# A change to a kernel

A Trainium2 kernel in raw Bass. Each change is traced through the code before it is run; then its result is given, and at the end why.

## The inputs

The reference program's inputs, by name, type and shape:

~~~text
L0_attn_x: float32 [2, 2048, 256]
L0_attn_W_kv: float32 [256, 64]
L0_attn_g_kv: float32 [64]
L0_attn_W_kdec: float32 [64, 256]
L0_attn_W_vdec: float32 [64, 256]
L0_attn_W_q: float32 [256, 128]
L0_attn_W_qdec: float32 [128, 256]
L0_attn_W_krope: float32 [256, 512]
L0_attn_W_qrope: float32 [128, 512]
L0_attn_W_o: float32 [256, 256]
L0_ffn_w_gate: int32 [768, 256]
L0_ffn_w_up: int32 [768, 256]
L0_ffn_w_down: int32 [256, 768]
~~~

## The kernel

This version passes the check below. Parts that the changes do not touch are left out, as marked.

~~~python
from contextlib import ExitStack
import concourse.bass as bass
from concourse import mybir
F32 = mybir.dt.float32
F32R = mybir.dt.float32r
BF16 = mybir.dt.bfloat16
I32 = mybir.dt.int32
ALU = mybir.AluOpType
ACT = mybir.ActivationFunctionType
AX = mybir.AxisListType
P = 128
B, T, C = 2, 2048, 256
TPB = T // P
NT = B * TPB
H, HD, RD = 16, 16, 32
QD = HD + RD
SL = 64
G = 4
NG = H // G
QB = 512
NQ = T // QB
HID = 768
SCALE = 1.0 / 127.0
LN_EPS = 1e-5
RMS_EPS = 1e-6
SM = float(QD) ** -0.5
VW = 17
class Engine:
    def __init__(self, sem):
        self.sem = sem
        self.count = 0
        self.seen = {}
        self.todo = []
    def wait(self, *tokens):
        flat = [t for tok in tokens if tok is not None for t in (tok if isinstance(tok[0], tuple) else (tok,))]
        for tok in flat:
            sem, value = tok
            if self.seen.get(id(sem), 0) < value:
                self.seen[id(sem)] = value
                self.todo.append(lambda e, s=sem, v=value: e.wait_ge(s, v))
    def op(self, fn, *tokens, inc=True):
        self.wait(*tokens)
        if inc:
            self.count += 1
            self.todo.append(lambda e: fn(e).then_inc(self.sem, 1))
        else:
            self.todo.append(fn)
        return (self.sem, self.count)
    def dma(self, out, in_, done, *tokens):
        self.wait(*tokens)
        sem, n = done
        n[0] += 16
        self.todo.append(lambda e: e.dma_start(out, in_).then_inc(sem, 16))
        return (sem, n[0])
    def run(self, e):
        for f in self.todo:
            f(e)
def build(nc, x, W_kv, g_kv, W_kdec, W_vdec, W_q, W_qdec, W_krope, W_qrope, W_o, wgT, wuT, wdT, cosd, sind, identd,
          maskd, qs, ks, aos, out):
    with ExitStack() as ctx:
        def sem(name):
            return ctx.enter_context(nc.semaphore(name))
        def dsem(name):
            return (sem(name), [0])
        pe, act, dve, pool, sp = (Engine(sem("s_" + n)) for n in ("pe", "act", "dve", "pool", "sp"))
        def sb(c, name, shape, dt=F32):
            return c.enter_context(nc.sbuf_tensor(name, shape, dt))
        ps = ctx.enter_context(nc.psum_tensor("ps", [P, 8, 512], F32))
        ident = sb(ctx, "ident", [P, P])
        identb = sb(ctx, "identb", [P, P], BF16)
        maskb = sb(ctx, "maskb", [P, P], BF16)
        negh = sb(ctx, "negh", [P, 1])
        attn = ExitStack()
        V = sb(attn, "V", [P, NT, H, VW])
        d_c = dsem("d_c")
        ident_in = sp.dma(ident[:, :], identd, d_c)
        ident_in = sp.dma(maskb[:, :], maskd, d_c)
        identb_ok = act.op(lambda e: e.activation(identb[:, :], ident[:, :], ACT.Copy), ident_in)
        negh_ok = pool.op(lambda e: e.memset(negh[:, :], -0.5))
        vone_ok = pool.op(lambda e: e.memset(V[:, :, :, HD:VW], 1.0))
        def rsqrt(dst, src, ready):
            return pool.op(lambda e: e.tensor_tensor(dst, src, negh[:, :], ALU.pow), ready, negh_ok)
        def pe_split(dst, terms, *tokens):
            pairs = [(x, y) for ah, al, bh, bl in terms for x, y in ((ah, bh), (ah, bl), (al, bh))]
            for i, (x, y) in enumerate(pairs):
                done = pe.op(lambda e, i=i, x=x, y=y: e.matmul(dst, x, y, start=i == 0, stop=i == len(pairs) - 1),
                             *tokens, inc=i == len(pairs) - 1)
            return done
        def phase1():
            c = ExitStack()
            WX = sb(c, "WX", [P, 2, 704])
            WKV = sb(c, "WKV", [64, 512])
            WQ = sb(c, "WQ", [P, 768])
# ... lines 94 to 96 left out
            gk = sb(c, "gk", [64, 1])
            cos = sb(c, "cos", [P, TPB, RD])
            sin = sb(c, "sin", [P, TPB, RD])
            NB = 3
            xs = sb(c, "xs", [P, 4, C])
            xn = sb(c, "xn", [P, NB, C])
            st = sb(c, "st", [P, NB, 16])
            xTh = sb(c, "xTh", [P, NB, 2, P], F32R)
            xTl = sb(c, "xTl", [P, NB, 2, P], F32R)
            kq = sb(c, "kq", [P, NB, 192])
# ... lines 107 to 109 left out
            t1 = sb(c, "t1", [P, 2, 2, 512])
            t2 = sb(c, "t2", [P, 2, 2, 512])
            qt = sb(c, "qt", [P, NB, H, SL])
            kt = sb(c, "kt", [P, NB, H, SL])
# ... lines 114 to 132 left out
            gap_ok = None
            for n in range(NB):
                pool.op(lambda e, n=n: e.memset(qt[:, n, :, QD:SL], 0.0))
                pool.op(lambda e, n=n: e.memset(kt[:, n, :, QD:QD + 1], 1.0))
                gap_ok = pool.op(lambda e, n=n: e.memset(kt[:, n, :, QD + 1:SL], 0.0))
            dx = [dsem(f"d_x{i}") for i in range(4)]
            dq = [dsem(f"d_q{i}") for i in range(NB)]
            free = {}
            def tile(t):
                n = t % NB
                b3 = t % 2
                x_in = sp.dma(xs[:, t % 4, :], x[t * P:(t + 1) * P, :], dx[t % 4], free.get(("xs", t % 4)))
                yield
                s = st[:, n, :]
                a = dve.op(lambda e: e.bn_stats(s[:, 0:6], xs[:, t % 4, :]), x_in, free.get(("st", n)))
                a = dve.op(lambda e: e.bn_aggr(s[:, 6:8], s[:, 0:6]), a)
                a = dve.op(lambda e: e.tensor_scalar(s[:, 8:9], s[:, 7:8], LN_EPS, None, ALU.add), a)
                r = rsqrt(s[:, 9:10], s[:, 8:9], a)
                yield
                xn_ok = dve.op(lambda e: e.tensor_scalar(xn[:, n, :], xs[:, t % 4, :], s[:, 6:7], s[:, 9:10],
                                                         ALU.subtract, ALU.mult), r, free.get(("xn", n)))
                free[("xs", t % 4)] = xn_ok
                for k in range(2):
                    tr = pe.op(lambda e, k=k: e.transpose(ps[:, 0, k * P:(k + 1) * P],
                                                          xn[:, n, k * P:(k + 1) * P], ident[:, :]),
                               xn_ok, ident_in, free.get("b0"), inc=k == 1)
                free[("xn", n)] = tr
                xh = act.op(lambda e: e.activation(xTh[:, n, :, :].rearrange("p k t -> p (k t)"), ps[:, 0, 0:256],
                                                   ACT.Copy), tr, free.get(("xT", n)))
# ... lines 162 to 178 left out
                a = dve.op(lambda e: e.tensor_scalar(s[:, 11:12], s[:, 10:11], 1.0 / 64.0, RMS_EPS,
                                                     ALU.mult, ALU.add), kq_ok)
                r = rsqrt(s[:, 12:13], s[:, 11:12], a)
                yield
                kvn = dve.op(lambda e: e.tensor_scalar(kq[:, n, 0:64], kq[:, n, 0:64], s[:, 12:13], None, ALU.mult),
                             r, kq_ok)
                free[("st", n)] = kvn
                pe.op(lambda e: e.transpose(ps[:, 1, P:2 * P], kq[:, n, 64:192], ident[:, :]), kq_ok, free.get("b1"),
                      inc=False)
                tr = pe.op(lambda e: e.transpose(ps[0:64, 1, 0:P], kq[:, n, 0:64], ident[:, :]), kvn)
                free[("kq", n)] = tr
                qh = act.op(lambda e: e.activation(kqTh[:, n, 1, :], ps[:, 1, P:2 * P], ACT.Copy),
                            tr, free.get(("kqT", n)))
                kvh = act.op(lambda e: e.activation(kqTh[0:64, n, 0, :], ps[0:64, 1, 0:P], ACT.Copy,
# ... lines 193 to 213 left out
                free["b4"] = v_ok
                qc = act.op(lambda e: e.activation(qt[:, n, :, RD:QD],
                                                   ps[:, 5, 0:256].rearrange("p (h d) -> p h d", h=H), ACT.Copy), p_qd)
                free["b5"] = qc
                done = []
                for j, (bank, ready, dst) in enumerate(((kr, pk, kt), (6, p_qr, qt))):
                    y = ps[:, bank, :].rearrange("p (h d) -> p h d", h=H)
                    u1 = t1[:, b3, j, :].rearrange("p (h d) -> p h d", h=H)
                    u2 = t2[:, b3, j, :].rearrange("p (h d) -> p h d", h=H)
                    cb = cos[:, t % TPB, :].unsqueeze(1).to_broadcast([P, H, RD])
                    sa = sin[:, t % TPB, 0:16].unsqueeze(1).to_broadcast([P, H, 16])
                    sc = sin[:, t % TPB, 16:32].unsqueeze(1).to_broadcast([P, H, 16])
                    dve.op(lambda e, u1=u1, y=y, cb=cb: e.tensor_tensor(u1, y, cb, ALU.mult),
                           ready, w_in, free.get(("t", b3, j)), inc=False)
                    dve.op(lambda e, u2=u2, y=y, sa=sa: e.tensor_tensor(u2[:, :, 0:16], y[:, :, 16:32], sa, ALU.mult),
                           inc=False)
                    a = dve.op(lambda e, u2=u2, y=y, sc=sc: e.tensor_tensor(u2[:, :, 16:32], y[:, :, 0:16], sc,
                                                                            ALU.mult))
                    free[("b", kr) if j == 0 else "b6"] = a
                    a = pool.op(lambda e, dst=dst, u1=u1, u2=u2: e.tensor_tensor(dst[:, n, :, 0:RD], u1, u2, ALU.add),
                                a, free.get(("kqt", n)))
                    free[("t", b3, j)] = a
                    done.append(a)
                yield
                sp.dma(ks[t * P:(t + 1) * P, :], kt[:, n, :, :].rearrange("p h d -> p (h d)"), dq[n], done[0], kc)
                free[("kqt", n)] = sp.dma(qs[t * P:(t + 1) * P, :], qt[:, n, :, :].rearrange("p h d -> p (h d)"),
                                          dq[n], done[1], qc)
                stored[t] = free[("kqt", n)]
            staggered([tile(t) for t in range(NT)])
            return c
        stored = {}
        def staggered(gens):
            live = []
            gens = list(gens)
            while gens or live:
                if gens:
                    live.append(gens.pop(0))
                for g in list(live):
                    if next(g, "end") == "end":
                        live.remove(g)
        def barrier():
            toks = [(e.sem, e.count) for e in (pe, act, dve, pool)]
            for e in (pe, act, dve, pool, sp):
                e.wait(*toks)
        c = phase1()
        c.close()
        barrier()
        for e in (pe, act, dve, pool, sp):
            e.wait(*stored.values())
        def phase2():
            c = ExitStack()
            NS = 4
            KT = sb(c, "KT", [P, 2, G, T], F32R)
            QA = sb(c, "QA", [P, NS, G, QB], F32R)
            QL = sb(c, "QL", [P, NS, 2, QB], F32R)
            tk = sb(c, "tk", [P, 2, 4, G * SL])
            tq = sb(c, "tq", [P, 2, 4, G * SL])
            Pt = sb(c, "Pt", [P, 4, 2, QB])
            mx = sb(c, "mx", [P, 2, 4, G, 4])
            nm = sb(c, "nm", [P, 2, 4 * G])
            nmT = sb(c, "nmT", [4 * G, 2, P], F32R)
            Os = sb(c, "Os", [P, 2, QB])
            rc = sb(c, "rc", [P, 2, 4, G])
            ao = sb(c, "ao", [P, 2, 4, G * HD])
            dk = [dsem(f"d_k{i}") for i in range(2)]
            dm = [dsem(f"d_m{i}") for i in range(2)]
            da = [dsem(f"d_a{i}") for i in range(2)]
            free = {}
            units = [(b, g, q) for b in range(B) for g in range(NG) for q in range(NQ)]
            NU = len(units)
# ... lines 284 to 286 left out
            def aux():
                ring[0] += 1
                bank = 5 + ring[0] % 3
                return bank, free.get(("ax", bank))
            def load(u):
                b, g, q = units[u]
                rows = slice((b * NQ + q) * QB, (b * NQ + q + 1) * QB)
                for w, (dst, src) in enumerate(((tk, ks), (tq, qs))):
                    loaded[u] = sp.dma(dst[:, u % 2, :, :], src[rows, g * G * SL:(g + 1) * G * SL]
                                       .rearrange("(t p) n -> p t n", p=P), dk[u % 2], free.get(("t", u % 2)))
            def prep(u):
                b, g, q = units[u]
                s, gs = u % NS, (b * NG + g) % 2
                cols = slice(q * QB, (q + 1) * QB)
                for hp in range(2):
                    for w, src in ((0, tk), (1, tq)):
# ... lines 303 to 319 left out
                        else:
# ... lines 321 to 329 left out
                            qready[u] = (dup, lo)
                        free[("ax", bank)] = (lo, dup) if w else (lo,)
                        yield 3
                if u + 1 < NU:
                    load(u + 1)
                for r in range(4):
                    for h in range(G):
                        for ch in range(q + 1):
                            bank, bank_free = aux()
                            n = QB if ch < q else (r + 1) * P
                            nn = max(n, 256)
                            mm = pe.op(lambda e, h=h, bank=bank, ch=ch, nn=nn, r=r: e.matmul(
# ... lines 342 to 370 left out
            def scores(u, kt, hp, slot):
                b, g, q = units[u]
                s, gs = u % NS, (b * NG + g) % 2
                c0 = max(0, kt - 4 * q) * P
                m0 = min(c0, QB - 256)
                for hh in range(2):
                    h = 2 * hp + hh
                    own = slice(64 * hh, 64 * hh + 64)
                    pe.op(lambda e, h=h: e.matmul(
                        ps[:, h, m0:QB], KT[:, gs, h, kt * P:(kt + 1) * P], QA[:, s, h, m0:QB],
                        start=True, stop=False),
                        mready[u], qready[u], kready[(b, g, q)], free.get(("S", hp)), inc=False)
                    mm = pe.op(lambda e, h=h, own=own: e.matmul(
                        ps[:, h, m0:QB], KT[own, gs, h, kt * P:(kt + 1) * P], QL[own, s, hp, m0:QB],
                        start=False, stop=True), inc=hh == 1)
                    if hh == 0:
                        slot()
                i = (2 * kt + hp) % 4
                ex = act.op(lambda e, i=i: e.activation(Pt[:, i, :, c0:QB], ps[:, 2 * hp:2 * hp + 2, c0:QB],
                                                        ACT.Exp, scale=SM), mm, free.get(("P", i)))
                free[("S", hp)] = ex
                if kt >= 4 * q:
                    ex = pool.op(lambda e, i=i: e.affine_select(
                        out=Pt[:, i, :, c0:c0 + P], in_=Pt[:, i, :, c0:c0 + P], compare_op=ALU.is_ge, fill=0.0,
                        base=0, pattern=[[0, 2], [1, P]], channel_multiplier=-1), ex)
                slot()
                return ex
            def values(u, kt, ready):
                b, g, q = units[u]
                c0 = max(0, kt - 4 * q) * P
                t = b * TPB + kt
                for hp in range(2):
                    i = (2 * kt + hp) % 4
                    for hh in range(2):
                        j = 2 * hp + hh
                        mm = pe.op(lambda e, i=i, hh=hh, j=j: e.matmul(
                            ps[32 * j:32 * j + VW, 4, c0:QB], V[:, t, g * G + j, :], Pt[:, i, hh, c0:QB],
                            start=kt == 0, stop=kt == 4 * q + 3, tile_position=(0, 32 * j)),
                            ready[0], ready[1], free.get("O"), inc=hh == 1)
                    free[("P", i)] = mm
                return mm
            def main(u, slot):
# ... lines 413 to 415 left out
                for kt in range(nk):
                    ready = [scores(u, kt, hp, slot) for hp in range(2)]
                    if pend:
                        last = values(u, kt - 1, pend)
                        slot()
                    pend = ready
                slot()
                last = values(u, nk - 1, pend)
                free[("Q", u % NS)] = last
                if q == NQ - 1:
                    free[("KT", (b * NG + g) % 2)] = last
                o_ok = dve.op(lambda e: e.tensor_copy(Os[:, u % 2, :], ps[:, 4, :]), last, free.get(("Os", u % 2)))
                free["O"] = o_ok
                return o_ok
            def finish(u, o_ok):
                b, g, q = units[u]
                bank, bank_free = aux()
                for r in range(4):
                    tr = pe.op(lambda e, r=r: e.transpose(ps[:, bank, r * P:(r + 1) * P],
                                                          Os[:, u % 2, r * P:(r + 1) * P], ident[:, :]),
                               o_ok, bank_free, inc=r == 3)
                free[("Os", u % 2)] = tr
                y = ps[:, bank, :].rearrange("p (n d) -> p n d", d=32)
                a = dve.op(lambda e: e.reciprocal(rc[:, u % 2, :, :].rearrange("p r h -> p (r h)"), y[:, :, HD]), tr)
                a = dve.op(lambda e: e.tensor_tensor(
                    ao[:, u % 2, :, :].rearrange("p r (h d) -> p (r h) d", h=G), y[:, :, 0:HD],
                    rc[:, u % 2, :, :].rearrange("p r h -> p (r h)").unsqueeze(2).to_broadcast([P, 4 * G, HD]),
                    ALU.mult), a, free.get(("ao", u % 2)))
                free[("ax", bank)] = a
                rows = slice((b * NQ + q) * QB, (b * NQ + q + 1) * QB)
                free[("ao", u % 2)] = sp.dma(
                    aos[rows, g * G * HD:(g + 1) * G * HD].rearrange("(r p) n -> p r n", p=P),
                    ao[:, u % 2, :, :], da[u % 2], a)
            state = {"main": 0, "prep": 0}
            def background():
                for u in range(NU):
                    while state["main"] < u - NS + 1 or (u >= 2 * NQ and state["main"] < u // NQ * NQ - NQ):
                        yield None
                    for cost in prep(u):
                        yield cost
                    state["prep"] = u + 1
            bg = background()
            load(0)
            bg_cost = [0.0]
            def advance():
                got = next(bg, None)
                if got is not None:
                    bg_cost[0] += got
                return got is not None
            AHEAD = 2
            while state["prep"] < AHEAD:
                if not advance():
                    break
            pergroup = sum(12 + 16 * (q + 1) + 3 for q in range(NQ))
            mainslots = [0]
            slots_group = sum(5 * (4 * q + 4) for q in range(NQ))
            bg_base = bg_cost[0]
            prev = []
            def slot():
                mainslots[0] += 1
                while bg_cost[0] - bg_base < mainslots[0] * pergroup / slots_group * 1.02:
                    if not advance():
                        break
                if prev and prev[0][2] == 0:
                    u, o_ok, _ = prev.pop(0)
                    finish(u, o_ok)
                elif prev:
                    prev[0][2] -= 1
# ... lines 484 to 492 left out
            for e in (sp, act):
                e.wait(free[("ao", 0)], free[("ao", 1)])
            return c
        c = phase2()
        c.close()
        attn.close()
        barrier()
        def phase3():
            c = ExitStack()
            wi = sb(c, "wi", [P, 3, 1536], I32)
            WOf = sb(c, "WOf", [P, 2 * C])
            wf = sb(c, "wf", [P, 1536])
            WH = sb(c, "WH", [P, 3, 1536], F32R)
            WL = sb(c, "WL", [P, 3, 1536], F32R)
            WOh, WOl = sb(c, "WOh", [P, 2 * C], F32R), sb(c, "WOl", [P, 2 * C], F32R)
            WGU = [[w[:, j, :].rearrange("p (k n) -> p k n", k=2) for j in range(2)] for w in (WH, WL)]
            WD = [w[:, 2, :].rearrange("p (k n) -> p k n", k=6) for w in (WH, WL)]
            WO = [w[:, :].rearrange("p (k n) -> p k n", k=2) for w in (WOh, WOl)]
# ... lines 511 to 517 left out
            sg = sb(c, "sg", [P, 3, QB])
            hf = sb(c, "hf", [P, 3, QB])
            hTh, hTl = sb(c, "hTh", [P, 2, 6, QB], F32R), sb(c, "hTl", [P, 2, 6, QB], F32R)
            ot = sb(c, "ot", [P, 4, C])
            d1 = dsem("d_w1")
            d2 = [dsem(f"d_w2{i}") for i in range(3)]
            wo_in = sp.dma(WOf[:, :].rearrange("p (k n) -> p k n", k=2), W_o.rearrange("(k p) n -> p k n", p=P), d1)
            w_in = [sp.dma(wi[:, j, :].rearrange("p (k n) -> p k n", k=(2, 2, 6)[j]),
                           src.rearrange("(k p) n -> p k n", p=P), d2[j]) for j, src in enumerate((wgT, wuT, wdT))]
            a = act.op(lambda e: e.activation(WOh[:, :], WOf[:, :], ACT.Copy), wo_in)
            wo_ok = dve.op(lambda e: e.tensor_tensor(WOl[:, :], WOf[:, :], WOh[:, :].bitcast(F32), ALU.subtract), a)
            w_ok = [None] * 3
            def weights(j, before):
                a = dve.op(lambda e: e.tensor_copy(wf[:, :], wi[:, j, :]), w_in[j], before)
                a = act.op(lambda e: e.activation(WH[:, j, :], wf[:, :], ACT.Copy), a)
                w_ok[j] = dve.op(lambda e: e.tensor_tensor(WL[:, j, :], wf[:, :], WH[:, j, :].bitcast(F32),
                                                           ALU.subtract), a)
                return w_ok[j]
            dx = [dsem(f"d_y{i}") for i in range(8)]
            do = [dsem(f"d_o{i}") for i in range(4)]
            free = {}
            outs = []
# ... lines 540 to 583 left out
            def ffn(blk):
                bb = blk % 2
                for m in range(6):
                    cols = slice(m * P, (m + 1) * P)
                    for w in range(2):
                        bank = 2 + w + 2 * (m % 2)
                        mm = pe_split(ps[:, bank, :], [(WGU[0][w][:, k, cols], WGU[1][w][:, k, cols],
                                                        yTh[:, bb, k, :], yTl[:, bb, k, :]) for k in range(2)],
                                      yready[4 * blk + 3], w_ok[w], free.get(("b", bank)))
                        if w == 0:
                            sg_ok = act.op(lambda e, bank=bank, m=m: e.activation(sg[:, m % 3, :], ps[:, bank, :],
                                                                                  ACT.Silu, scale=SCALE),
                                           mm, free.get(("sg", m % 3)))
                            free[("b", bank)] = sg_ok
                        else:
                            h_ok = dve.op(lambda e, bank=bank, m=m: e.scalar_tensor_tensor(
                                out=hf[:, m % 3, :], in0=ps[:, bank, :], scalar=SCALE, in1=sg[:, m % 3, :],
                                op0=ALU.mult, op1=ALU.mult), mm, sg_ok, free.get(("hf", m % 3)))
                            free[("b", bank)] = free[("sg", m % 3)] = h_ok
                            a = act.op(lambda e, m=m: e.activation(hTh[:, bb, m, :], hf[:, m % 3, :], ACT.Copy), h_ok,
                                       free.get(("hT", bb)))
                            h_lo = pool.op(lambda e, m=m: e.tensor_tensor(
                                hTl[:, bb, m, :], hf[:, m % 3, :], hTh[:, bb, m, :].bitcast(F32), ALU.subtract), a,
                                free.get(("hT", bb)))
                            free[("hf", m % 3)] = h_lo
                    yield
                free[("yT", bb)] = mm
                hready[blk] = h_lo
            hready = {}
            def down(blk):
                bb = blk % 2
                for r in range(4):
                    t = 4 * blk + r
                    rows = slice(r * P, (r + 1) * P)
                    mm = pe_split(ps[:, 6, 0:C], [(hTh[:, bb, m, rows], hTl[:, bb, m, rows], WD[0][:, m, :],
                                                   WD[1][:, m, :]) for m in range(6)], hready[blk], w_ok[2],
                                  free.get("b6"))
                    free[("hT", bb)] = mm
                    o = dve.op(lambda e, r=r, t=t: e.scalar_tensor_tensor(
                        out=ot[:, r, :], in0=ps[:, 6, 0:C], scalar=SCALE, in1=x2[:, t % 12, :], op0=ALU.mult,
                        op1=ALU.add), mm, free.get(("ot", r)))
                    free["b6"] = free[("x2", t % 12)] = o
                    free[("ot", r)] = sp.dma(out[t * P:(t + 1) * P, :], ot[:, r, :], do[r], o)
                    outs.append(free[("ot", r)])
                    yield
            NBK = NT // 4
            live = []
            queue = [attn_out(t) for t in range(NT)]
            def stage(limit):
                if queue and NT - len(queue) < limit:
                    g = queue.pop(0)
                    live.append(g)
                for g in list(live):
                    if next(g, "end") == "end":
                        live.remove(g)
            stage(4)
            stage(4)
            a = weights(0, None)
            stage(4)
            a = weights(1, a)
            while live or NT - len(queue) < 4:
                stage(4)
            weights(2, a)
            for blk in range(NBK + 1):
                main = list_of(ffn(blk) if blk < NBK else iter(()), down(blk - 1) if blk else iter(()))
                for g in main:
                    next(g, None)
                    if blk + 1 < NBK:
                        stage(4 * blk + 8)
                while live and blk + 1 < NBK:
                    stage(4 * blk + 8)
            sp.wait(*outs)
            return c
        def list_of(a, b):
            return [a, b, a, b, a, a, b, a, b, a, a, b]
# ... lines 659 to 665 left out
            def _(e, eng=eng):
                eng.run(e)
def kernel(**inputs):
# ... lines 669 to 675 left out
    cos = np.cos(emb).astype(np.float32)
    sin = np.sin(emb).astype(np.float32)
    sin = np.concatenate([-sin[:, 0:RD // 2], sin[:, RD // 2:RD]], -1)
# ... lines 679 to 691 left out
    for name, arr in arrays.items():
        feeds[name + "_dram"] = arr
        args.append(nc.dram_tensor(name + "_dram", arr.shape, mybir.dt.from_np(arr.dtype), kind="ExternalInput").ap())
    qs = nc.dram_tensor("q_scratch", (B * T, H * SL), F32, kind="Internal").ap()
    ks = nc.dram_tensor("k_scratch", (B * T, H * SL), F32, kind="Internal").ap()
    aos = nc.dram_tensor("a_scratch", (B * T, C), F32, kind="Internal").ap()
    o = nc.dram_tensor("out_dram", (B * T, C), F32, kind="ExternalOutput").ap()
# ... lines 699 to 702 left out
~~~

## The check

Each version is built for the chip and then run in the instruction-level simulator with its race detector on. The run must end, and the outputs must be finite and agree with the reference within bounds. A version can fail by a data race, a semaphore race, a deadlock, NaN or inf, wrong values, a read of memory that it has not written, or a refusal by the build. The simulator fills memory that was never written with NaN and refuses most reads of bytes that still belong to an earlier tile. The race detector takes semaphore waits and drains, with what follows from them, as order. Queue order serves between TensorE's matmuls and transposes, except in the row-tile case below; on another engine it does not order a compute instruction's write after an earlier compute instruction's read, whatever the distance. It also counts as data races, when nothing orders them, two engines on one PSUM bank and 32-partition quadrant, reads included; two matmuls from different row tiles of one tiling mode into one bank and quadrant; and two Pool instructions in which different Q7 cores both read or both write the same 16 partitions, the cores being counted from each operand's start partition. A wait on an engine's compute instruction covers its earlier compute instructions. Most reads of SBUF or PSUM bytes last written under another tensor's name are refused, padding included.

## Change 1, to the kernel above

~~~diff
--- before.py
+++ after.py
@@ -31,6 +31,8 @@
         self.count = 0
         self.seen = {}
         self.todo = []
+        self.only = set()
+        self.fork = None
     def wait(self, *tokens):
         flat = [t for tok in tokens if tok is not None for t in (tok if isinstance(tok[0], tuple) else (tok,))]
         for tok in flat:
@@ -38,8 +40,12 @@
             if self.seen.get(id(sem), 0) < value:
                 self.seen[id(sem)] = value
                 self.todo.append(lambda e, s=sem, v=value: e.wait_ge(s, v))
-    def op(self, fn, *tokens, inc=True):
+    def op(self, fn, *tokens, inc=True, only=False):
         self.wait(*tokens)
+        if only:
+            self.todo.append(fn)
+            self.only.add(len(self.todo) - 1)
+            return (self.sem, self.count)
         if inc:
             self.count += 1
             self.todo.append(lambda e: fn(e).then_inc(self.sem, 1))
@@ -53,8 +59,18 @@
         self.todo.append(lambda e: e.dma_start(out, in_).then_inc(sem, 16))
         return (sem, n[0])
     def run(self, e):
-        for f in self.todo:
+        at, flag = self.fork or (len(self.todo), None)
+        for f in self.todo[:at]:
             f(e)
+        if self.fork:
+            value = e.value_load(flag, min_val=0, max_val=1)
+            with e.If(value):
+                for f in self.todo[at:]:
+                    f(e)
+            with e.Else():
+                for i, f in enumerate(self.todo[at:]):
+                    if at + i not in self.only:
+                        f(e)
 def build(nc, x, W_kv, g_kv, W_kdec, W_vdec, W_q, W_qdec, W_krope, W_qrope, W_o, wgT, wuT, wdT, cosd, sind, identd,
           maskd, qs, ks, aos, out):
     with ExitStack() as ctx:
@@ -70,6 +86,9 @@
         identb = sb(ctx, "identb", [P, P], BF16)
         maskb = sb(ctx, "maskb", [P, P], BF16)
         negh = sb(ctx, "negh", [P, 1])
+        flag = sb(ctx, "flag", [1, 1], I32)
+        WH = sb(ctx, "WH", [P, 3, 1536], F32R)
+        WL = sb(ctx, "WL", [P, 3, 1536], F32R)
         attn = ExitStack()
         V = sb(attn, "V", [P, NT, H, VW])
         d_c = dsem("d_c")
@@ -80,11 +99,14 @@
         vone_ok = pool.op(lambda e: e.memset(V[:, :, :, HD:VW], 1.0))
         def rsqrt(dst, src, ready):
             return pool.op(lambda e: e.tensor_tensor(dst, src, negh[:, :], ALU.pow), ready, negh_ok)
-        def pe_split(dst, terms, *tokens):
-            pairs = [(x, y) for ah, al, bh, bl in terms for x, y in ((ah, bh), (ah, bl), (al, bh))]
-            for i, (x, y) in enumerate(pairs):
+        def pe_split(dst, terms, *tokens, low=None):
+            hh = [(ah, bh, False) for ah, al, bh, bl in terms]
+            la = [(al, bh, low == "a") for ah, al, bh, bl in terms]
+            lb = [(ah, bl, low == "b") for ah, al, bh, bl in terms]
+            pairs = hh + (la + lb if low == "a" else lb + la)
+            for i, (x, y, only) in enumerate(pairs):
                 done = pe.op(lambda e, i=i, x=x, y=y: e.matmul(dst, x, y, start=i == 0, stop=i == len(pairs) - 1),
-                             *tokens, inc=i == len(pairs) - 1)
+                             *tokens, inc=i == len(pairs) - 1, only=only)
             return done
         def phase1():
             c = ExitStack()
@@ -97,7 +119,7 @@
             gk = sb(c, "gk", [64, 1])
             cos = sb(c, "cos", [P, TPB, RD])
             sin = sb(c, "sin", [P, TPB, RD])
-            NB = 3
+            NB = 5
             xs = sb(c, "xs", [P, 4, C])
             xn = sb(c, "xn", [P, NB, C])
             st = sb(c, "st", [P, NB, 16])
@@ -135,6 +157,30 @@
                 pool.op(lambda e, n=n: e.memset(qt[:, n, :, QD:SL], 0.0))
                 pool.op(lambda e, n=n: e.memset(kt[:, n, :, QD:QD + 1], 1.0))
                 gap_ok = pool.op(lambda e, n=n: e.memset(kt[:, n, :, QD + 1:SL], 0.0))
+            wi = sb(c, "wi", [P, 1536], I32)
+            wm = sb(c, "wm", [P, 4])
+            dwi = dsem("d_wi")
+            def ffn_weights():
+                a = None
+                for j, src in enumerate((wgT, wuT, wdT)):
+                    w = sp.dma(wi[:, :].rearrange("p (k n) -> p k n", k=(2, 2, 6)[j]),
+                               src.rearrange("(k p) n -> p k n", p=P), dwi, a)
+                    yield
+                    yield
+                    a = act.op(lambda e, j=j: e.activation(WH[:, j, :], wi[:, :], ACT.Copy), w)
+                    a = dve.op(lambda e, j=j: e.tensor_tensor(WL[:, j, :], wi[:, :], WH[:, j, :].bitcast(F32),
+                                                              ALU.subtract), a)
+                    yield
+                b_ = dve.op(lambda e: e.tensor_reduce(wm[:, 0:1], WL[:, :, :].bitcast(F32)
+                                                      .rearrange("p j n -> p (j n)"), AX.X, ALU.max,
+                                                      apply_absolute_value=True), a)
+                yield
+                tr = pe.op(lambda e: e.transpose(ps[0:1, 1, 256:384], wm[:, 0:1], ident[:, :]), b_, ident_in,
+                           free.get("b1"))
+                a = dve.op(lambda e: e.tensor_reduce(wm[0:1, 1:2], ps[0:1, 1, 256:384], AX.X, ALU.max), tr)
+                free["b1"] = a
+                flag_ok.append(dve.op(lambda e: e.tensor_scalar(flag[:, :], wm[0:1, 1:2], 0.0, None, ALU.is_gt), a))
+                yield
             dx = [dsem(f"d_x{i}") for i in range(4)]
             dq = [dsem(f"d_q{i}") for i in range(NB)]
             free = {}
@@ -149,9 +195,12 @@
                 a = dve.op(lambda e: e.tensor_scalar(s[:, 8:9], s[:, 7:8], LN_EPS, None, ALU.add), a)
                 r = rsqrt(s[:, 9:10], s[:, 8:9], a)
                 yield
-                xn_ok = dve.op(lambda e: e.tensor_scalar(xn[:, n, :], xs[:, t % 4, :], s[:, 6:7], s[:, 9:10],
-                                                         ALU.subtract, ALU.mult), r, free.get(("xn", n)))
+                a = dve.op(lambda e: e.scalar_tensor_tensor(out=s[:, 13:14], in0=s[:, 6:7], scalar=-1.0,
+                                                            in1=s[:, 9:10], op0=ALU.mult, op1=ALU.mult), r)
+                xn_ok = act.op(lambda e: e.activation(xn[:, n, :], xs[:, t % 4, :], ACT.Identity, bias=s[:, 13:14],
+                                                      scale=s[:, 9:10]), a, free.get(("xn", n)))
                 free[("xs", t % 4)] = xn_ok
+                yield
                 for k in range(2):
                     tr = pe.op(lambda e, k=k: e.transpose(ps[:, 0, k * P:(k + 1) * P],
                                                           xn[:, n, k * P:(k + 1) * P], ident[:, :]),
@@ -183,6 +232,7 @@
                 kvn = dve.op(lambda e: e.tensor_scalar(kq[:, n, 0:64], kq[:, n, 0:64], s[:, 12:13], None, ALU.mult),
                              r, kq_ok)
                 free[("st", n)] = kvn
+                yield
                 pe.op(lambda e: e.transpose(ps[:, 1, P:2 * P], kq[:, n, 64:192], ident[:, :]), kq_ok, free.get("b1"),
                       inc=False)
                 tr = pe.op(lambda e: e.transpose(ps[0:64, 1, 0:P], kq[:, n, 0:64], ident[:, :]), kvn)
@@ -239,9 +289,12 @@
                 free[("kqt", n)] = sp.dma(qs[t * P:(t + 1) * P, :], qt[:, n, :, :].rearrange("p h d -> p (h d)"),
                                           dq[n], done[1], qc)
                 stored[t] = free[("kqt", n)]
-            staggered([tile(t) for t in range(NT)])
+            gens = [tile(t) for t in range(NT)]
+            gens.insert(NT // 2, ffn_weights())
+            staggered(gens)
             return c
         stored = {}
+        flag_ok = []
         def staggered(gens):
             live = []
             gens = list(gens)
@@ -272,7 +325,7 @@
             mx = sb(c, "mx", [P, 2, 4, G, 4])
             nm = sb(c, "nm", [P, 2, 4 * G])
             nmT = sb(c, "nmT", [4 * G, 2, P], F32R)
-            Os = sb(c, "Os", [P, 2, QB])
+            Os = sb(c, "Os", [P, QB])
             rc = sb(c, "rc", [P, 2, 4, G])
             ao = sb(c, "ao", [P, 2, 4, G * HD])
             dk = [dsem(f"d_k{i}") for i in range(2)]
@@ -294,7 +347,7 @@
                 for w, (dst, src) in enumerate(((tk, ks), (tq, qs))):
                     loaded[u] = sp.dma(dst[:, u % 2, :, :], src[rows, g * G * SL:(g + 1) * G * SL]
                                        .rearrange("(t p) n -> p t n", p=P), dk[u % 2], free.get(("t", u % 2)))
-            def prep(u):
+            def turn(u):
                 b, g, q = units[u]
                 s, gs = u % NS, (b * NG + g) % 2
                 cols = slice(q * QB, (q + 1) * QB)
@@ -332,6 +385,9 @@
                         yield 3
                 if u + 1 < NU:
                     load(u + 1)
+            def maxima(u):
+                b, g, q = units[u]
+                s, gs = u % NS, (b * NG + g) % 2
                 for r in range(4):
                     for h in range(G):
                         for ch in range(q + 1):
@@ -384,7 +440,7 @@
                         ps[:, h, m0:QB], KT[own, gs, h, kt * P:(kt + 1) * P], QL[own, s, hp, m0:QB],
                         start=False, stop=True), inc=hh == 1)
                     if hh == 0:
-                        slot()
+                        slot((QB - m0) / QB)
                 i = (2 * kt + hp) % 4
                 ex = act.op(lambda e, i=i: e.activation(Pt[:, i, :, c0:QB], ps[:, 2 * hp:2 * hp + 2, c0:QB],
                                                         ACT.Exp, scale=SM), mm, free.get(("P", i)))
@@ -393,7 +449,7 @@
                     ex = pool.op(lambda e, i=i: e.affine_select(
                         out=Pt[:, i, :, c0:c0 + P], in_=Pt[:, i, :, c0:c0 + P], compare_op=ALU.is_ge, fill=0.0,
                         base=0, pattern=[[0, 2], [1, P]], channel_multiplier=-1), ex)
-                slot()
+                slot((QB - m0) / QB)
                 return ex
             def values(u, kt, ready):
                 b, g, q = units[u]
@@ -417,14 +473,14 @@
                     ready = [scores(u, kt, hp, slot) for hp in range(2)]
                     if pend:
                         last = values(u, kt - 1, pend)
-                        slot()
+                        slot(1.0)
                     pend = ready
-                slot()
+                slot(1.0)
                 last = values(u, nk - 1, pend)
                 free[("Q", u % NS)] = last
                 if q == NQ - 1:
                     free[("KT", (b * NG + g) % 2)] = last
-                o_ok = dve.op(lambda e: e.tensor_copy(Os[:, u % 2, :], ps[:, 4, :]), last, free.get(("Os", u % 2)))
+                o_ok = dve.op(lambda e: e.tensor_copy(Os[:, :], ps[:, 4, :]), last, free.get("Os"))
                 free["O"] = o_ok
                 return o_ok
             def finish(u, o_ok):
@@ -432,9 +488,9 @@
                 bank, bank_free = aux()
                 for r in range(4):
                     tr = pe.op(lambda e, r=r: e.transpose(ps[:, bank, r * P:(r + 1) * P],
-                                                          Os[:, u % 2, r * P:(r + 1) * P], ident[:, :]),
+                                                          Os[:, r * P:(r + 1) * P], ident[:, :]),
                                o_ok, bank_free, inc=r == 3)
-                free[("Os", u % 2)] = tr
+                free["Os"] = tr
                 y = ps[:, bank, :].rearrange("p (n d) -> p n d", d=32)
                 a = dve.op(lambda e: e.reciprocal(rc[:, u % 2, :, :].rearrange("p r h -> p (r h)"), y[:, :, HD]), tr)
                 a = dve.op(lambda e: e.tensor_tensor(
@@ -447,12 +503,16 @@
                     aos[rows, g * G * HD:(g + 1) * G * HD].rearrange("(r p) n -> p r n", p=P),
                     ao[:, u % 2, :, :], da[u % 2], a)
             state = {"main": 0, "prep": 0}
+            def may_turn(u):
+                return state["main"] >= u - NS + 1 and (u < 2 * NQ or state["main"] >= u // NQ * NQ - NQ)
             def background():
+                yield from turn(0)
                 for u in range(NU):
-                    while state["main"] < u - NS + 1 or (u >= 2 * NQ and state["main"] < u // NQ * NQ - NQ):
-                        yield None
-                    for cost in prep(u):
-                        yield cost
+                    if u + 1 < NU:
+                        while not may_turn(u + 1):
+                            yield None
+                        yield from turn(u + 1)
+                    yield from maxima(u)
                     state["prep"] = u + 1
             bg = background()
             load(0)
@@ -462,18 +522,20 @@
                 if got is not None:
                     bg_cost[0] += got
                 return got is not None
-            AHEAD = 2
-            while state["prep"] < AHEAD:
-                if not advance():
-                    break
-            pergroup = sum(12 + 16 * (q + 1) + 3 for q in range(NQ))
-            mainslots = [0]
-            slots_group = sum(5 * (4 * q + 4) for q in range(NQ))
-            bg_base = bg_cost[0]
+            while state["prep"] < 1:
+                advance()
+            base = bg_cost[0]
+            group_cost = sum(12 + 16 * (q + 1) + 3 for q in range(NQ))
+            group_main = sum(5 * 4 * q + 4 * (1 + 0.75 + 0.5 + 0.5) + 4 for q in range(NQ))
+            LEAD = 0.48
+            done = [0.0]
+            def target():
+                m = done[0] / group_main
+                return base + group_cost * (m + LEAD * min(1.0, m / 0.6))
             prev = []
-            def slot():
-                mainslots[0] += 1
-                while bg_cost[0] - bg_base < mainslots[0] * pergroup / slots_group * 1.02:
+            def slot(weight):
+                done[0] += weight
+                while bg_cost[0] < target():
                     if not advance():
                         break
                 if prev and prev[0][2] == 0:
@@ -499,11 +561,9 @@
         barrier()
         def phase3():
             c = ExitStack()
-            wi = sb(c, "wi", [P, 3, 1536], I32)
+            pe.wait(flag_ok[0])
+            pe.fork = (len(pe.todo), flag[0:1, 0:1])
             WOf = sb(c, "WOf", [P, 2 * C])
-            wf = sb(c, "wf", [P, 1536])
-            WH = sb(c, "WH", [P, 3, 1536], F32R)
-            WL = sb(c, "WL", [P, 3, 1536], F32R)
             WOh, WOl = sb(c, "WOh", [P, 2 * C], F32R), sb(c, "WOl", [P, 2 * C], F32R)
             WGU = [[w[:, j, :].rearrange("p (k n) -> p k n", k=2) for j in range(2)] for w in (WH, WL)]
             WD = [w[:, 2, :].rearrange("p (k n) -> p k n", k=6) for w in (WH, WL)]
@@ -520,19 +580,9 @@
             hTh, hTl = sb(c, "hTh", [P, 2, 6, QB], F32R), sb(c, "hTl", [P, 2, 6, QB], F32R)
             ot = sb(c, "ot", [P, 4, C])
             d1 = dsem("d_w1")
-            d2 = [dsem(f"d_w2{i}") for i in range(3)]
             wo_in = sp.dma(WOf[:, :].rearrange("p (k n) -> p k n", k=2), W_o.rearrange("(k p) n -> p k n", p=P), d1)
-            w_in = [sp.dma(wi[:, j, :].rearrange("p (k n) -> p k n", k=(2, 2, 6)[j]),
-                           src.rearrange("(k p) n -> p k n", p=P), d2[j]) for j, src in enumerate((wgT, wuT, wdT))]
             a = act.op(lambda e: e.activation(WOh[:, :], WOf[:, :], ACT.Copy), wo_in)
             wo_ok = dve.op(lambda e: e.tensor_tensor(WOl[:, :], WOf[:, :], WOh[:, :].bitcast(F32), ALU.subtract), a)
-            w_ok = [None] * 3
-            def weights(j, before):
-                a = dve.op(lambda e: e.tensor_copy(wf[:, :], wi[:, j, :]), w_in[j], before)
-                a = act.op(lambda e: e.activation(WH[:, j, :], wf[:, :], ACT.Copy), a)
-                w_ok[j] = dve.op(lambda e: e.tensor_tensor(WL[:, j, :], wf[:, :], WH[:, j, :].bitcast(F32),
-                                                           ALU.subtract), a)
-                return w_ok[j]
             dx = [dsem(f"d_y{i}") for i in range(8)]
             do = [dsem(f"d_o{i}") for i in range(4)]
             free = {}
@@ -589,7 +639,7 @@
                         bank = 2 + w + 2 * (m % 2)
                         mm = pe_split(ps[:, bank, :], [(WGU[0][w][:, k, cols], WGU[1][w][:, k, cols],
                                                         yTh[:, bb, k, :], yTl[:, bb, k, :]) for k in range(2)],
-                                      yready[4 * blk + 3], w_ok[w], free.get(("b", bank)))
+                                      yready[4 * blk + 3], free.get(("b", bank)), low="a")
                         if w == 0:
                             sg_ok = act.op(lambda e, bank=bank, m=m: e.activation(sg[:, m % 3, :], ps[:, bank, :],
                                                                                   ACT.Silu, scale=SCALE),
@@ -616,8 +666,8 @@
                     t = 4 * blk + r
                     rows = slice(r * P, (r + 1) * P)
                     mm = pe_split(ps[:, 6, 0:C], [(hTh[:, bb, m, rows], hTl[:, bb, m, rows], WD[0][:, m, :],
-                                                   WD[1][:, m, :]) for m in range(6)], hready[blk], w_ok[2],
-                                  free.get("b6"))
+                                                   WD[1][:, m, :]) for m in range(6)], hready[blk], free.get("b6"),
+                                  low="b")
                     free[("hT", bb)] = mm
                     o = dve.op(lambda e, r=r, t=t: e.scalar_tensor_tensor(
                         out=ot[:, r, :], in0=ps[:, 6, 0:C], scalar=SCALE, in1=x2[:, t % 12, :], op0=ALU.mult,
@@ -636,14 +686,8 @@
                 for g in list(live):
                     if next(g, "end") == "end":
                         live.remove(g)
-            stage(4)
-            stage(4)
-            a = weights(0, None)
-            stage(4)
-            a = weights(1, a)
             while live or NT - len(queue) < 4:
                 stage(4)
-            weights(2, a)
             for blk in range(NBK + 1):
                 main = list_of(ffn(blk) if blk < NBK else iter(()), down(blk - 1) if blk else iter(()))
                 for g in main:
~~~

### Trace

1. Hunks in order.
   - `Engine`: adds `only`, `fork`, and an If/Else in `run`.
   - Top level: `flag`, `WH` and `WL` (2 × 18432 bytes) become permanent.
   - `pe_split`: pairs reordered, with low terms optionally marked `only`.
   - Phase 1: `NB` 3 to 5, `wi`, `wm`, semaphore `d_wi`, and `ffn_weights` using PSUM bank 1 columns 256:384. `xn` moves to ACT through `s[:, 13:14]`, with two more yields.
   - Phase 2: `Os` loses a buffer, `prep` splits into `turn` and `maxima`, and `slot` takes a weight.
   - Phase 3: weight conversion and `w_ok` go, and PE forks on `flag`.

2. Do both PE branches post the same semaphore counts? An `only` operation returns before `self.count += 1` and posts nothing. In `ffn` there are two terms, giving hh, hh, la, la, lb, lb. Index 0 (start) is hh, and index 5 (stop and increment) is lb, not `only`. In `down` there are six terms and 18 pairs: hh 0–5, lb 6–11 (`only`), la 12–17. Stop and increment sit on 17. Else keeps start, stop and increment.
   - Waits are appended by `self.wait(*tokens)` before the index is recorded with `self.only.add(len(self.todo) - 1)`, so only the matmul is dropped. Counts agree.

3. Is dropping right numerically? Else runs when flag is 0, meaning max |WL| is 0. In `ffn`, al is `WGU[1]`, the low weights; in `down`, bl is `WD[1]`. The dropped products are zero exactly when flag is 0. With `low=None` nothing is marked, and only the addition order changes. Both branches therefore agree.

4. Who writes `flag` before PE loads it? The DVE `is_gt` writes int32 0 or 1, inside `min_val=0, max_val=1`. `pe.wait(flag_ok[0])` precedes `pe.fork`, and the phase barriers already made PE wait on DVE. The load is ordered.

5. `ffn_weights` by hand.
   - j=0: DMA into `wi` raises `d_wi` to 16; ACT waits and writes `WH[:,0]`; DVE waits for ACT and writes `WL[:,0]`.
   - j=1: the DMA carries `a`, the DVE subtract, so both readers of `wi` are done; value 32. j=2: the same, 48. Only one DMA is ever in flight on this semaphore.
   - The shapes k=2,2,6 each cover 1536 elements.
   - The reduce reads all of `WL` after the last subtract, through its own semaphore wait. The PE transpose takes `wm[:, 0:1]`, 128 by 1, into one partition. DVE then writes a different column of `wm`.
   - Every byte read has a writer under the same name. int32 input is read with conversion and ACT output goes to SBUF.

6. Does bank 1 collide with a tile's use? The transpose waits `free.get("b1")`, the DVE read waits `tr`, and `free["b1"] = a` is set without a yield between. The next tile transpose carries `free.get("b1")`. Whether a tile yields between its bank 1 transposes and its own `free["b1"]` is in left-out lines. Transposes accumulate nothing here, so the bits do not matter.

7. Is the moved `xn` ordered? `s[:, 13:14]` is written by DVE after `r`, ACT waits on that, and the write carries `free.get(("xn", n))`.
   - `free[("xs", t % 4)]` is now the ACT token. `bn_stats` finished earlier along the same chain, so the next DMA is covered.
   - The next `bn_stats` in slot n waits `kvn`, which follows kq, the transposes and `xn_ok`, so ACT's reads of `s` are covered too.

8. Are `free` entries set before they are looked up, with more stages? Older generators run first in a round, and slot n returns five tiles later. `st` is taken at stage 2 and released at the `kvn` stage. The two yields push that release later, and `NB = 5` raises the allowed lag from 3 to 5. `xs` is taken at stage 1 and released at stage 3, within its ring of 4. The inserted generator only delays tile 16 onward. Pads of `qt` and `kt` are set for n 0 to 4.

9. `Os` single buffer. Unit u's copy carries `free.get("Os")`, and `finish(u-1)` sets it to its last transpose. The shortest unit (q=0) issues 20 slots, and a queued finish fires after its countdown, whose start value is left out. PE reads therefore finish before the overwrite once finish has been emitted.

10. `turn`/`maxima`. Start: `turn(0)`, `turn(1)` (main 0 ≥ -2), `maxima(0)`, prep=1, so the first loop ends.
    - Middle, u+1=8: needs main ≥ 5 and main ≥ 4, so group 0's KT half is finished with. Last: u+1=NU is skipped.
    - For main(u), `turn(u+1)` needs main ≥ u-2, already true. No emission loop is stuck.
    - QA slot u%4 is reused after main(u-4), with the same `free[("Q", …)]`. `load(u+2)` into the slot of u follows `turn(u)`.

11. Space, phase 2: KT 65536, QA 32768, QL 16384, tk and tq 16384, Pt 16384, mx/nm/nmT 1664, Os 2048, rc 128, ao 2048 make 153344. V 34816, WH and WL 36864, and constants about 1032 bring 226056 bytes.
    - The Trainium skill's SBUF page gives 229376 active, and about 212992 after a 16 KiB software-DMA descriptor scratch. The total fits the first by 3320 and exceeds the second by 13064.
    - Every printed DMA is issued by `sp`, the hardware path, which by the skill's DMA page uses no such ring. How much scratch this build reserves is set in left-out lines of `kernel`. Halving `Os` fits a budget near 226 KB, and would be pointless against one of 212992. This stays open, leaning towards fitting.

12. Phase 3 without `w_ok`: PE reads WH and WL, last written in phase 1 by ACT and DVE. Two `barrier()` calls give PE waits on both engines' counts. The removed waits guarded only removed writes.

13. No ordering or numeric fault was found. The riskiest new access is PE's load of `flag` with the WH/WL reads behind it, closed by `pe.wait(flag_ok[0])` and the barriers. The remaining danger is a build refusal for space in phase 2, which depends on the scratch reservation; second is bank 1 in the unseen tile lines. The forecast is a pass, with the space limit as main doubt.

Verdict before the run: it passes the check (chance of passing: 68 in 100).

### Result

The version was refused by the build.

~~~text
AssertionError: ran out of SBUF while allocating tensor Pt (dt.float32[128, 4, 2, 512]); need 16384B, have 8992B (base=220352, top=229344)
  line 743, in kernel: build(nc, *args, qs, ks, aos, o)
  line 558, in build: c = phase2()
  line 324, in phase2: Pt = sb(c, "Pt", [P, 4, 2, QB])
  line 83, in sb: return c.enter_context(nc.sbuf_tensor(name, shape, dt))
~~~

## Trying a fix

Step 11 left this open and leaned the wrong way. At `Pt`, `base=220352` and `top=229344` leave 8992 bytes. `KT`, `QA`, `QL`, `tk` and `tq` take 131072, so 89280 lie below them. `V`, `WH`, `WL` and the constants explain about 72768; the rest is likely the descriptor scratch. `Pt` through `ao` need 22272, so phase 2 would end at 242624, 13280 too high. Making `WH` and `WL` permanent (36864 bytes) set it off; halving `Os` returned only 2048. A repair must free 13280 bytes while the weights stay resident. `NS = 3` frees 12288 from `QA` and `QL`, and `may_turn` follows `NS`. A single `ao` frees 1024 more. `NS = 2` would leave no room to prepare the next unit's maxima during `main`.

~~~diff
--- before.py
+++ after.py
@@ -316,5 +316,5 @@
         def phase2():
             c = ExitStack()
-            NS = 4
+            NS = 3
             KT = sb(c, "KT", [P, 2, G, T], F32R)
             QA = sb(c, "QA", [P, NS, G, QB], F32R)
@@ -328,5 +328,5 @@
             Os = sb(c, "Os", [P, QB])
             rc = sb(c, "rc", [P, 2, 4, G])
-            ao = sb(c, "ao", [P, 2, 4, G * HD])
+            ao = sb(c, "ao", [P, 4, G * HD])
             dk = [dsem(f"d_k{i}") for i in range(2)]
             dm = [dsem(f"d_m{i}") for i in range(2)]
@@ -495,12 +495,12 @@
                 a = dve.op(lambda e: e.reciprocal(rc[:, u % 2, :, :].rearrange("p r h -> p (r h)"), y[:, :, HD]), tr)
                 a = dve.op(lambda e: e.tensor_tensor(
-                    ao[:, u % 2, :, :].rearrange("p r (h d) -> p (r h) d", h=G), y[:, :, 0:HD],
+                    ao[:, :, :].rearrange("p r (h d) -> p (r h) d", h=G), y[:, :, 0:HD],
                     rc[:, u % 2, :, :].rearrange("p r h -> p (r h)").unsqueeze(2).to_broadcast([P, 4 * G, HD]),
-                    ALU.mult), a, free.get(("ao", u % 2)))
+                    ALU.mult), a, free.get("ao"))
                 free[("ax", bank)] = a
                 rows = slice((b * NQ + q) * QB, (b * NQ + q + 1) * QB)
-                free[("ao", u % 2)] = sp.dma(
+                free["ao"] = free[("ao", u % 2)] = sp.dma(
                     aos[rows, g * G * HD:(g + 1) * G * HD].rearrange("(r p) n -> p r n", p=P),
-                    ao[:, u % 2, :, :], da[u % 2], a)
+                    ao[:, :, :], da[u % 2], a)
             state = {"main": 0, "prep": 0}
             def may_turn(u):
~~~

Phase 2 should end at 229312, 32 bytes below `top`, so any unseen allocation above 32 bytes would break it. `turn(u + 1)` now needs `main` at least u - 1, which holds before `main(u)`, and that slot's last reader is already emitted. Each write of `ao` waits for the preceding store, and both store tokens still reach the final wait. Left-out lines that assume four slots, or a fault in the PE fork, remain the risks. Chance of passing: 70 in 100.

The patched version failed with a data race.

~~~text
PsumBankConflict: PSUM bank conflict (core 0): DVE READ(ps) and the earlier PE WRITE(ps) both use PSUM bank 3, partitions 0-31, and nothing orders them: the earlier instruction is PE instruction #369 and engine DVE is only synchronized with PE instructions through #363. Two engines may not access one 2048-byte PSUM bank within the same 32-partition quadrant at the same time, reads included and whether or not their bytes overlap (here partitions 0-127 on PE and 0-127 on DVE): the bank is one single-ported RAM per partition and the hardware does not arbitrate. On trn2 the NEFF runs to completion and NRT reports TRAINIUM_NC_ERROR_TYPE_PSUM_COLLISION (NRT_EXEC_COMPLETED_WITH_ERR, code 1004), a colliding read can return corrupted data and a colliding Activation or DVE write is mostly dropped; measured for every pairing of a PE write, an Activation read or write and a DVE read or write in one block, clean across quadrants and across banks. Order the two with a semaphore wait, or put them on different banks. (neuron-cc's scheduler fences such pairs, in a pass concourse does not run; Tile se
~~~

### A second try, on top of the first

The refusal for space is gone; a fault of change 1 that it hid now shows. The message, cut at its end, has DVE reading PSUM bank 3 after PE's unordered write #369. The key `("b", kr)` suggests that `kr` alternates between two banks, likely 3 and 7, and that its projection is issued before `kq_ok` is used. Tile t + 2 may then reuse tile t's bank at most two rounds later, since older tiles run first. The `yield` added after `free[("st", n)] = kvn` makes the rope's read three rounds late: tile t + 2 looks up `free` before tile t has set it. `NB = 5` widens SBUF rings, not these banks. The write and its release must again lie two rounds apart, so that `yield` goes; the one after `xn_ok` precedes the write and stays.

~~~diff
--- before.py
+++ after.py
@@ -233,5 +233,4 @@
                              r, kq_ok)
                 free[("st", n)] = kvn
-                yield
                 pe.op(lambda e: e.transpose(ps[:, 1, P:2 * P], kq[:, n, 64:192], ident[:, :]), kq_ok, free.get("b1"),
                       inc=False)
~~~

With the `yield` gone, the distance from the projection into bank `kr` to its release is that of the kernel that passed, so tile t + 2 finds tile t's token and PE waits for the DVE reads. Space is unchanged, and the `xn` stage lies within the `xs` ring of 4. Still unproven are the bank 1 use in `ffn_weights`, the single `Os`, three `QA` slots in left-out lines, and the PE fork. Chance of passing: 72 in 100.

The patched version passed the check.

The run confirms that phase 2 fits and that no race remains in the check; the patched version was not run on a chip. The patch cures both faults. It gives up one `QA`/`QL` slot, the second `ao` buffer and one added `yield`, while resident weights and the PE fork stay. That `kr` alternates between two banks, and that its write and its release lay two rounds apart before change 1, are guesses, since the lines that would show it are left out; the pass fits both without proving them.

## Why change 1 failed

By the message and the Trainium skill's SBUF page, about 208 KiB per partition are usable, and each phase must fit with all it inherits. Before, `WH` and `WL` were allocated in phase 3, after `attn.close()`.

The second rule, as the second message states it: two engines need order on one bank and quadrant. Before, `kvn` and its transposes shared a stage, so the bank's release likely preceded its reuse.

On a chip. The build refuses this version, so no program exists and nothing reaches a chip.

The trace in hindsight. Step 11 went wrong. Its shortfall of 13064 was only 216 bytes below the real 13280. It left the 16 KiB reservation open and leaned against it because "Every printed DMA is issued by `sp`, the hardware path", which does not show that unused scratch is not reserved. The SBUF page subtracts the scratch whichever queue is used.

It also read intent into the edit: "Halving `Os` fits a budget near 226 KB". A saving of 2048 bytes is no evidence of how much the build allows.

Step 13 named the space limit as main doubt but still forecast a pass, and said "No ordering or numeric fault was found", which the second run refuted. Step 8 counted the added yields against the `st` and `xs` rings but not against the PSUM bank `kr`, which `NB = 5` does not widen. Its sentence "The two yields push that release later" is also false: the second `yield` comes after `free[("st", n)] = kvn`, so only the first delays the release of `st`. The bank 1 doubt of step 6 is no shown fault: the patched version passed with the transpose into `ps[0:1, 1, 256:384]` unchanged.

To carry over. When a change moves buffers to an outer scope, add up every phase that now carries them against about 208 KiB per partition, which is 224 KiB less the 16 KiB scratch, even if all printed DMAs come from `sp`. When it adds a `yield`, count the rounds between write and release for every ring the stage spans, PSUM banks included.
